# A change to a kernel

A Trainium2 kernel in Tile. Each change is traced through the code before it is run; then its result is given, and at the end why.

## The inputs

From the reference program:

~~~python
kernel_name = 'mk_sandwich_d1_jaxref_r8_993c89'
~~~

The reference program's inputs, by name, type and shape:

~~~text
L0_attn_hidden_states: float32 [32, 256, 128]
L0_attn_encoder_hidden_states: float32 [1, 256, 128]
L0_attn_scorer_logits: float32 [1, 256]
L0_attn_ln1_g: float32 [128]
L0_attn_ln1_b: float32 [128]
L0_attn_c_attn_w: float32 [128, 384]
L0_attn_c_attn_b: float32 [384]
L0_attn_attn_proj_w: float32 [128, 128]
L0_attn_attn_proj_b: float32 [128]
L0_attn_lnx_g: float32 [128]
L0_attn_lnx_b: float32 [128]
L0_attn_q_attn_w: float32 [128, 128]
L0_attn_q_attn_b: float32 [128]
L0_attn_x_kv_w: float32 [128, 256]
L0_attn_x_kv_b: float32 [256]
L0_attn_x_proj_w: float32 [128, 128]
L0_attn_x_proj_b: float32 [128]
L0_attn_ln2_g: float32 [128]
L0_attn_ln2_b: float32 [128]
L0_attn_fc_w: float32 [128, 512]
L0_attn_fc_b: float32 [512]
L0_attn_mlp_proj_w: float32 [512, 128]
L0_attn_mlp_proj_b: float32 [128]
L0_ffn_gate_w: float32 [128, 8]
L0_ffn_gate_b: float32 [8]
L0_ffn_sw1: float32 [1, 128, 256]
L0_ffn_sb1: float32 [1, 256]
L0_ffn_sw2: float32 [1, 128, 128]
L0_ffn_sb2: float32 [1, 128]
L0_ffn_rw1: float32 [8, 128, 256]
L0_ffn_rb1: float32 [8, 256]
L0_ffn_rw2: float32 [8, 128, 128]
L0_ffn_rb2: float32 [8, 128]
~~~

## The kernel

This version passes the check below. Parts that the changes do not touch are left out, as marked.

~~~python
from contextlib import ExitStack
import concourse.bass as bass
import concourse.tile as tile
from concourse import mybir
from concourse._compat import with_exitstack
from concourse.masks import make_identity
F32 = mybir.dt.float32
BF16 = mybir.dt.bfloat16
AF = mybir.ActivationFunctionType
ALU = mybir.AluOpType
AX = mybir.AxisListType
PSUM = bass.MemoryType.PSUM
P = 128
D = 128
S = 256
NH = 16
HD = 8
NG = 4
NJ = 4
FF = 512
NE = 8
EPS = 1e-5
SCALE = HD ** -0.5
NEG = -1e30
LAG = 13
V_BUFS = 4
QK_BUFS = 4
AHEAD = 7
COLS = ["ln1_g", "ln1_b", "lnx_g", "lnx_b", "ln2_g", "ln2_b", "bq", "bk", "bqx", "bkx", "bv", "bvx"]
C_FC = len(COLS)
C_B1 = C_FC + FF // P
NCOL = C_B1 + 2 * (NE + 1)
R_BO, R_BOX, R_BM, R_SC = 0, D, 2 * D, 3 * D
R_GB = R_SC + S
NROW = R_GB + NE
@with_exitstack
def transformer_moe_kernel(ctx: ExitStack, tc: tile.TileContext, ins, out: bass.AP):
    nc = tc.nc
    x_in = ins["x"]
    NT = x_in.shape[0] // P
    NB = NT // 2
    const = ctx.enter_context(tc.tile_pool(name="const", bufs=1))
    h_all = const.tile([P, NT, D], F32, name="h_all")
    xv = x_in.rearrange("(n p) d -> p n d", p=P)
# ... lines 45 to 61 stand in the diff
    def row(at, n):
        return rows[:, at : at + n]
    ident = const.tile([P, P], F32, name="ident")
    make_identity(nc, ident)
    ident_b = const.tile([P, P], BF16, name="ident_b")
# ... lines 67 to 122 stand in the diff
        mv = pool.tile([P, n, 2], F32, tag=f"mv{tag}", name="mv")
        for i, s in enumerate(srcs):
            nc.vector.bn_stats(st[:, i, :], s)
            nc.vector.bn_aggr(mv[:, i, :], st[:, i, :])
        return mv
    def rsqrt(pool, mv, mul, add, tag):
        n = mv.shape[1]
        r = pool.tile([P, n], F32, tag=f"r{tag}", name="r")
        nc.gpsimd.tensor_scalar(r, mv[:, :, 1], mul, add, ALU.mult, ALU.add)
        nc.gpsimd.tensor_tensor(r, r, nhalf[:, 0:n], ALU.pow)
        return r
    def normed(dst, src, mv, r, i):
        nc.vector.tensor_scalar(dst, src, mv[:, i, 0:1], r[:, i : i + 1], ALU.subtract, ALU.mult)
    with ExitStack() as actx:
        wk = actx.enter_context(tc.tile_pool(name="wk", bufs=3))
# ... lines 138 to 144 stand in the diff
                nc.tensor.transpose(pt[:, i * P : (i + 1) * P], s, ident)
            n = len(srcs) * P
            if g is None:
# ... lines 148 to 188 stand in the diff
            return t.rearrange("p s (j x) -> p s j x", x=41)[:, :, :, 0:n]
        def values(w, xT, dst):
            pv = bank("pv")
            for t in range(2):
                nc.tensor.matmul(pv[:, t * D : (t + 1) * D], lhsT=xT[:, t * P : (t + 1) * P], rhs=w,
                                 start=True, stop=True)
# ... lines 195 to 222 stand in the diff
            held[key] = x
        def give(key, x):
            assert held.pop(key) is x
        class Attention:
            def __init__(self, b, cross):
                self.b, self.cross = b, cross
                self.hs = [h_all[:, 2 * b + t, :] for t in range(2)]
                self.ms, self.mp, self.wts, self.avs, self.done = {}, {}, {}, {}, 0
# ... lines 231 to 236 stand in the diff
                    mv = moments(wk, self.hs, "a")
                    r = rsqrt(wk, mv, 1.0, EPS, "a")
                    for t in range(2):
                        normed(self.xn[:, t, :], self.hs[t], mv, r, t)
                else:
                    xs = [self.x[:, t, :] for t in range(2)]
                    mv = moments(wk, xs, "a")
                    r1 = rsqrt(wk, mv, 1.0, EPS, "a")
                    r2 = rsqrt(wk, mv, 1.0 + EPS, EPS * EPS, "b")
# ... lines 246 to 253 stand in the diff
                transposed([self.xn[:, 0, :], self.xn[:, 1, :]], c_of[n + "_g"], c_of[n + "_b"], self.xT)
            def projections(self):
# ... lines 256 to 274 stand in the diff
                for qb in range(2):
                    n = 4 if qb == 0 and not self.cross else 2
                    out += [(qb, range(j, j + n), gp) for j in range(0, NJ, n) for gp in range(2)]
                return out
            def maxima(self, qb, js, gp):
                nk = S if qb else (P + 2 if self.cross else P)
                n = len(js)
                if qb not in self.ms:
                    self.ms[qb] = wl.tile([P, NG, NJ], F32, tag="m", name="m")
                m = self.ms[qb]
                work, tiles = {}, []
                for g in (2 * gp, 2 * gp + 1):
                    st = slice(32 * g, 32 * g + 32)
                    t3 = bank("sc")[:, 0 : n * nk].rearrange("p (c k) -> p c k", k=nk)
                    tiles.append((g, t3))
                    todo = [(nk, t3[:, c, :], self.qs[st, j, qb * P : qb * P + P], self.kr[st, j, part, 0:nk],
                             (c, part) == (0, 0)) for c, j in enumerate(js) for part in range(3)]
                    for a in range(5 if self.cross and not qb else 4):
                        k0 = qb * P + 32 * a
                        w = min(32, nk - k0)
                        todo.append((n * w, t3[:, :, k0 : k0 + w], eye_q[self.cross][st, a, :],
                                     tri_q[st, 0:w].unsqueeze(1).to_broadcast([32, n, w]), False))
                    work[g] = todo
                def after():
                    for g, t3 in tiles:
                        nc.vector.tensor_reduce(m[:, g, js[0] : js[0] + n], t3, AX.X, ALU.max, negate=True)
                return work, after
            def split(self, qb):
                m = self.ms[qb]
                mp = self.mp[qb] = mps[self.cross, qb, self.b % 2]
                r = wk.tile([P, NG, NJ], F32, tag="mr", name="mr")
                for i in range(3):
                    p = mp[:, :, NJ * i : NJ * i + NJ]
                    nc.gpsimd.tensor_copy(p, m if i == 0 else r)
                    if i < 2:
                        nc.gpsimd.tensor_tensor(r, m if i == 0 else r, p, ALU.subtract)
            def turned_maxima(self, qb):
                if qb == 0:
                    self.mT = wl.tile([P, S], BF16, tag="mT", name="mT")
                pt = ps.tile([P, P], BF16, tag="ps", name="pt_m")
                nc.tensor.transpose(pt, self.mp[qb].rearrange("p g r -> p (g r)"), ident_b)
                nc.scalar.copy(self.mT[:, qb * P : qb * P + P], pt)
            def key_halves(self):
                out = []
                for kb in range(2):
                    n = 4 if kb and not self.cross else 2
                    out += [(kb, range(j, j + n), gp) for j in range(0, NJ, n) for gp in range(2)]
                return out
            def queries(self, kb):
                q0 = 0 if kb == 0 else (P - 2 if self.cross else P)
                return q0, S - q0
            def weights(self, kb, js, gp):
# ... lines 327 to 329 left out
                for g in (2 * gp, 2 * gp + 1):
                    st = slice(32 * g, 32 * g + 32)
                    t = bank("st")[:, 0 : n * nq]
                    t3 = t.rearrange("p (c q) -> p c q", q=nq)
                    tiles.append((g, t))
                    todo = []
                    for c, j in enumerate(js):
                        for part in range(3):
                            todo.append((nq, t3[:, c, :], self.kr[st, j, part, kb * P : kb * P + P],
                                         self.qs[st, j, q0:S], (c, part) == (0, 0)))
                        todo.append((nq, t3[:, c, :], pick[st, j, :], self.mT[st, q0:S], False))
                    for a in range(4):
                        at = 32 * a - (2 if self.cross and kb == 0 else 0)
                        skip = max(0, -at)
# ... lines 344 to 359 left out
            def weighted(self, qb):
                av = bank("av")[:, 0:S].rearrange("p (h q) -> p h q", h=2)
                todo = []
                for kb in range(2):
                    at, _ = self.queries(kb)
# ... lines 365 to 379 left out
            def back(self):
                pa = bank("pa").rearrange("p (t h r) -> p t h r", t=2, h=2)
                for t in range(2):
                    for h in range(2):
                        nc.tensor.transpose(pa[:, t, h, :], self.avs[t][:, h, :], ident)
                rec = wk.tile([P, 2, 2, NG, 2], F32, tag="rec", name="rec")
                self.a = wk.tile([P, 2, NG, NJ, HD], F32, tag="a", name="a")
                for t in range(2):
                    of = pa[:, t].rearrange("p h (s r) -> p h s r", r=32)[:, :, :, 0:18].rearrange(
                        "p h s (j x) -> p h s j x", x=9)
                    nc.vector.reciprocal(rec[:, t], of[:, :, :, :, HD])
                    nc.vector.tensor_tensor(self.a[:, t].rearrange("p s (h j) d -> p h s j d", h=2), of[:, :, :, :, 0:HD],
                                            rec[:, t].unsqueeze(4).to_broadcast([P, 2, NG, 2, HD]), ALU.mult)
            def turned_back(self):
                pt = bank("pt_a")
                for t in range(2):
                    nc.tensor.transpose(pt[:, t * P : t * P + P],
                                        self.a[:, t].rearrange("p s j d -> p (s j d)"), ident)
                self.aT = wk.tile([P, S], F32, tag="aT", name="aT")
                nc.scalar.copy(self.aT, pt[:, 0:S])
            def joined(self):
                po = bank("po")
                for t in range(2):
                    nc.tensor.matmul(po[:, t * D : t * D + D], lhsT=self.aT[:, t * P : t * P + P],
                                     rhs=wox if self.cross else wo, start=True, stop=True)
                nc.vector.tensor_tensor(h_all[:, 2 * self.b : 2 * self.b + 2, :],
                                        po[:, 0 : 2 * D].rearrange("p (t d) -> p t d", t=2),
                                        h_all[:, 2 * self.b : 2 * self.b + 2, :], ALU.add)
        def issue(*works):
            todo = {}
            for w in works:
                for g, t in w.items():
                    todo.setdefault(g, []).extend(t)
            done = dict.fromkeys(todo, 0)
            while todo:
                g = min(todo, key=lambda g: done[g])
                cost, dst, lhsT, rhs, start = todo[g].pop(0)
                done[g] += cost + 8
                nc.tensor.matmul(dst, lhsT=lhsT, rhs=rhs, start=start, stop=False, skip_group_check=True)
                if not todo[g]:
                    del todo[g]
        pairs = [(Attention(b, False), Attention(b, True)) for b in range(NB)]
        extra, filled = {}, {}
        def on(step, f, *args):
            extra.setdefault(step, []).append((f, args))
        def full(step, cost, f, *args):
            e = step + step % 2
            if filled.get(e, 0) + cost > 1.9 and filled.get(e + 2, 0) < filled.get(e, 0):
                e += 2
            filled[e] = filled.get(e, 0) + cost
            on(e, f, *args)
            return e
        by_query, by_key, first, free = {}, {}, {}, {}
        at = begun = ended = 0
        cross = True
        while ended < NB:
            ready = ended < begun and first[ended] <= at
            cross = begun == NB or (ready and not cross) or begun - ended == AHEAD
            if cross:
                x = pairs[ended][1]
                at = max(at, first[ended])
                ended += 1
            else:
                x = pairs[begun][0]
                begun += 1
            at = max(at, *(free.get((x.cross, what, x.b % n), at) for what, n in (("qk", QK_BUFS), ("v", V_BUFS))))
            at += at % 2
            halves, keys = x.query_halves(), x.key_halves()
            s = at
            at += len(halves)
# ... lines 450 to 455 stand in the diff
            if not x.cross:
                full(e + 2, 0.55, x.values)
            for i, h in enumerate(halves):
                by_query[s + i] = (x, h)
            for qb in range(2):
                last = s + max(i for i, h in enumerate(halves) if h[0] == qb)
                on(last + 1, x.split, qb)
                e = full(last + 3, 0.13, x.turned_maxima, qb)
                assert e < s + LAG
            for i, h in enumerate(keys):
                by_key[s + LAG + i] = (x, h)
            end = s + LAG + len(keys)
            free[x.cross, "qk", x.b % QK_BUFS] = end + 14
            half = end if x.cross else s + LAG + sum(h[0] == 0 for h in keys)
            e = full(half + 1, 1.2 if x.cross else 0.9, x.weighted, 0)
            e = full(max(e, end + 1), 1.8, x.weighted, 1)
            free[x.cross, "v", x.b % V_BUFS] = e + 12
            e = full(e + 2, 0.5, x.back)
# ... lines 474 to 479 stand in the diff
                works = []
                for t in (s, s + 1):
                    works += [x.maxima(*h) for x, h in [by_query[t]]] if t in by_query else []
                    works += [x.weights(*h) for x, h in [by_key[t]]] if t in by_key else []
                issue(*[w for w, _ in works])
                for _, after in works:
                    after()
                for f, args in sorted(extra.get(s, []) + extra.get(s + 1, []),
                                      key=lambda e: e[0].__name__ == "weighted"):
                    f(*args)
# ... lines 490 to 503 stand in the diff
    nc.sync.dma_start(out=w1[:, NE, :], in_=ins["sw1"])
    nc.sync.dma_start(out=w2[:, 0:NE, :], in_=ins["rw2"].rearrange("e f d -> f e d"))
    nc.sync.dma_start(out=w2[:, NE, :], in_=ins["sw2"])
    xnT = h_all.rearrange("p n d -> p (n d)")
    lg = late.tile([P, NT, NE], F32, name="lg")
    CH = 4
    NCH = NT // CH
    cwp = late.tile([P, NT, 32], BF16, name="cwp")
    nc.gpsimd.memset(cwp, 0.0)
    nc.gpsimd.memset(cwp[:, :, 3 * NE : 3 * NE + 1], 1.0)
    rank = late.tile([P, NE], F32, name="rank")
    for e in range(NE):
        nc.gpsimd.memset(rank[:, e : e + 1], float(NE - e))
    sel_e = late.tile([P, NE], F32, name="sel_e")
    nc.vector.tensor_reduce(
        sel_e, ident.rearrange("p (t r) -> p r t", r=32)[:, 0:NE, :], AX.X, ALU.add)
    for i in range(1, 3):
        more = late.tile([P, NE], F32, name=f"sel_{i}")
        nc.vector.tensor_reduce(
            more, ident.rearrange("p (t r) -> p r t", r=32)[:, NE * i : NE * i + NE, :], AX.X, ALU.add)
        nc.vector.tensor_tensor(sel_e, sel_e, more, ALU.add)
    sel = late.tile([P, NE, P], BF16, name="sel")
    nc.vector.tensor_copy(sel, sel_e.unsqueeze(2).to_broadcast([P, NE, P]))
    bias2 = late.tile([P, D], F32, name="bias2")
    nc.gpsimd.memset(bias2, 0.0)
    for t in range(4):
        for i in range(3):
            at = 32 * t + NE * i
            nc.sync.dma_start(out=bias2[at : at + NE, :], in_=ins["rb2"])
        nc.sync.dma_start(out=bias2[32 * t + 3 * NE : 32 * t + 3 * NE + 1, :], in_=ins["sb2"])
    bias3 = late.tile([P, 3, D], BF16, name="bias3")
    def in_parts(eng, dst, src):
        for i in range(3):
            eng.tensor_copy(dst[i], src)
            if i < 2:
                eng.tensor_tensor(src, src, dst[i], ALU.subtract)
    in_parts(nc.gpsimd, [bias3[:, i, :] for i in range(3)], bias2)
    GC = 4
    def choose(pool, k):
        n = GC * CH
        t0 = k * n
        def big_t(name):
            return pool.tile([P, n, NE], F32, tag=name, name=name)
        def small_t(name):
            return pool.tile([P, n], F32, tag=name, name=name)
        def bc(a):
            return a.unsqueeze(2).to_broadcast([P, n, NE])
        rank_b = rank.unsqueeze(1).to_broadcast([P, n, NE])
        def first_of(src, mx, name):
            at = big_t(f"at{name}")
            nc.vector.tensor_tensor(at, src, bc(mx), ALU.is_equal)
            nc.vector.tensor_tensor(at, at, rank_b, ALU.mult)
            top = small_t(f"top{name}")
            nc.vector.tensor_reduce(top, at, AX.X, ALU.max)
            one = big_t(f"one{name}")
            nc.vector.tensor_tensor(one, at, bc(top), ALU.is_equal)
            return one
        l = lg[:, t0 : t0 + n, :]
        mx1 = small_t("mx1")
        nc.vector.tensor_reduce(mx1, l, AX.X, ALU.max)
# ... lines 564 to 586 stand in the diff
            nc.gpsimd.tensor_scalar(s, s, -1.0, None, ALU.mult)
            return s
        def tiles_of(t):
            return [t[:, i, :] for i in range(CH)]
        class Chunk:
            def __init__(self, c):
                self.c = c
                self.sl = slice(c * CH, c * CH + CH)
                self.hs = h_all[:, self.sl, :]
                self.xs = x_all[:, self.sl, :]
            def wide(self, name, bufs):
                return wk.tile([P, CH, D], F32, tag=name, name=name, bufs=bufs)
            def stats_in(self):
                mv = moments(wk, tiles_of(self.hs), "a")
                self.r = rsqrt(wk, mv, 1.0, EPS, "a")
                self.s = shift(mv, self.r, "a")
                self.xn = self.wide("xn", 2)
            def norm_in(self, i):
                nc.scalar.activation(self.xn[:, i, :], self.hs[:, i, :], AF.Identity,
                                     bias=self.s[:, i : i + 1], scale=self.r[:, i : i + 1])
            def residual(self):
                self.h3 = self.wide("h3", 6)
                nc.gpsimd.tensor_tensor(self.h3, self.hs, row(R_BM, D).unsqueeze(1).to_broadcast([P, CH, D]), ALU.add)
            def turned(self):
                pt = bank("pt")
                for i in range(CH):
                    nc.tensor.transpose(pt[:, i * P : (i + 1) * P], self.xn[:, i, :], ident)
                self.xT = wk.tile([P, CH * P], F32, tag="xT", name="xT")
                nc.scalar.activation(self.xT, pt, AF.Identity, bias=c_of["ln2_b"], scale=c_of["ln2_g"])
            def up(self, f):
                if f == 0:
                    self.g = gp_.tile([P, FF // P, CH * P], F32, tag="g", name="g")
                pf = bank("pf")
                nc.tensor.matmul(pf, lhsT=wfc[:, f * P : (f + 1) * P], rhs=self.xT, start=True, stop=True)
                nc.scalar.activation(self.g[:, f, :], pf, AF.Gelu_apprx_tanh, bias=col(C_FC + f))
            def down(self):
                po = bank("po").rearrange("p (i d) -> p i d", d=D)
                for i in range(CH):
                    for f in range(FF // P):
                        nc.tensor.matmul(po[:, i, :], lhsT=self.g[:, f, i * P : (i + 1) * P], rhs=wmlp[:, f, :],
                                         start=f == 0, stop=f == FF // P - 1)
                nc.vector.tensor_tensor(self.h3, po, self.h3, ALU.add)
                mv = moments(wk, tiles_of(self.h3), "b")
                self.r = rsqrt(wk, mv, 1.0, EPS, "b")
                self.s = shift(mv, self.r, "b")
            def norm_out(self, i):
                nc.scalar.activation(self.h3[:, i, :], self.h3[:, i, :], AF.Identity,
                                     bias=self.s[:, i : i + 1], scale=self.r[:, i : i + 1])
            def add(self):
                nc.gpsimd.tensor_tensor(self.xs, self.xs, self.h3, ALU.add)
            def stats_again(self):
                self.mv = moments(wk, tiles_of(self.xs), "c")
                self.r = rsqrt(wk, self.mv, 1.0, EPS, "c")
            def norm_again(self):
                self.xm = self.wide("xm", 2)
                for i in range(CH):
                    normed(self.xm[:, i, :], self.xs[:, i, :], self.mv, self.r, i)
            def turned_again(self):
                pt = bank("pt")
                for i in range(CH):
                    nc.tensor.transpose(pt[:, i * P : (i + 1) * P], self.xm[:, i, :], ident)
                nc.scalar.copy(xnT[:, self.c * CH * P : (self.c + 1) * CH * P], pt)
            def gate(self):
                pg = bank("pg")[:, 0 : CH * NE].rearrange("p (i e) -> p i e", e=NE)
                for i in range(CH):
                    t = self.c * CH + i
                    nc.tensor.matmul(pg[:, i, :], lhsT=xnT[:, t * P : (t + 1) * P], rhs=wgate, start=True, stop=True)
                nc.vector.tensor_tensor(
                    lg[:, self.sl, :], pg, row(R_GB, NE).unsqueeze(1).to_broadcast([P, CH, NE]), ALU.add)
        pieces = [(7, "norm_again"), (0, "stats_in")]
        for f in range(FF // P):
            pieces += [(3, "up", f), (1, "norm_in", f)]
        pieces += [(1, "residual"), (2, "turned"), (6, "stats_again"), (7, "turned_again")]
# ... lines 660 to 674 stand in the diff
    def experts(c):
        rhs = xnT[:, c * CH * P : (c + 1) * CH * P]
        pw = ps.tile([P, P], BF16, tag="ps", name="pw")
        nc.tensor.transpose(pw, cwp[:, c * CH : (c + 1) * CH, :].rearrange("p t r -> p (t r)"), ident_b)
        cwd = wk.tile([P, CH, P], BF16, tag="cwd", name="cwd")
        nc.vector.tensor_tensor(
            cwd, pw.unsqueeze(1).to_broadcast([P, CH, P]),
            div32.unsqueeze(2).to_broadcast([P, CH, P]), ALU.mult)
        h = hp.tile([P, NE + 1, CH * P], F32, tag="h", name="h")
        for e in range(NE + 1):
            pa = bank("pa")
            pb = bank("pb")
            nc.tensor.matmul(pa, lhsT=w1[:, e, 0:D], rhs=rhs, start=True, stop=True)
            nc.tensor.matmul(pb, lhsT=w1[:, e, D : 2 * D], rhs=rhs, start=True, stop=True)
            sa = wk.tile([P, CH * P], F32, tag="sa", name="sa")
            nc.scalar.activation(sa, pa, AF.Silu, bias=col(C_B1 + 2 * e))
            nc.vector.scalar_tensor_tensor(h[:, e, :], pb, col(C_B1 + 2 * e + 1), sa, ALU.add, ALU.mult)
            if e < NE:
                pc = bank("pc")
                nc.tensor.matmul(pc, lhsT=sel[:, e, :], rhs=cwd.rearrange("p t q -> p (t q)"),
                                 start=True, stop=True)
                nc.vector.tensor_tensor(h[:, e, :], h[:, e, :], pc, ALU.mult)
        yield
        po = bank("po").rearrange("p (i d) -> p i d", d=D)
        for i in range(CH):
            for e in range(NE + 1):
                nc.tensor.matmul(po[:, i, :], lhsT=h[:, e, i * P : (i + 1) * P], rhs=w2[:, e, :],
                                 start=e == 0, stop=False)
            for j in range(3):
                nc.tensor.matmul(po[:, i, :], lhsT=cwd[:, i, :], rhs=bias3[:, j, :], start=False, stop=j == 2)
        mv = moments(wk, [po[:, i, :] for i in range(CH)], "d")
        r = rsqrt(wk, mv, 1.0, EPS, "d")
        y = wk.tile([P, CH, D], F32, tag="y", name="y")
        for i in range(CH):
# ... lines 709 to 717 stand in the diff
def kernel(**inputs):
    import numpy as np
    import concourse.bacc as bacc
    from concourse.bass_utils import run_bass_kernel_spmd
    a = {k.replace("L0_attn_", "").replace("L0_ffn_", ""): np.asarray(v) for k, v in inputs.items()}
    shape = a["hidden_states"].shape
    def halves(b):
        return [b[..., i : i + P].reshape(-1, P) for i in range(0, b.shape[-1], P)]
    turn = np.arange(D).reshape(NG, NJ, HD).transpose(1, 0, 2).reshape(-1)
    turn_w = {"c_attn": 2, "q_attn": 1, "x_kv": 1}
    for n, k in turn_w.items():
        order = np.concatenate([i * D + turn for i in range(k)] + [np.arange(k * D, a[n + "_b"].shape[-1])])
# ... lines 730 to 732 left out
    named |= {"bq": qkv_b[0], "bk": qkv_b[1], "bqx": a["q_attn_b"].reshape(1, P), "bkx": kvx_b[0], "bv": qkv_b[2], "bvx": kvx_b[1]}
    packed = [named[n] for n in COLS] + halves(a["fc_b"])
    b1 = np.concatenate([a["rb1"], a["sb1"]])
    packed.append(b1.reshape(2 * (NE + 1), P))
    rows = [a["attn_proj_b"], a["x_proj_b"], a["mlp_proj_b"], a["scorer_logits"], a["gate_b"]]
    given = {
        "x": a["hidden_states"].reshape(-1, D),
        "enc": a["encoder_hidden_states"].reshape(-1, D),
        "cols": np.concatenate(packed).T,
        "rows": np.concatenate([r.reshape(-1) for r in rows]),
# ... lines 743 to 746 left out
    for n in ("c_attn_w", "attn_proj_w", "q_attn_w", "x_kv_w", "x_proj_w", "fc_w", "mlp_proj_w", "gate_w",
# ... lines 748 to 750 left out
    arrays, ins = {}, {}
    for name, v in given.items():
        v = np.ascontiguousarray(v)
        arrays[f"in_{name}_dram"] = v
        ins[name] = nc.dram_tensor(f"in_{name}_dram", v.shape, mybir.dt.from_np(v.dtype), kind="ExternalInput").ap()
    o = nc.dram_tensor("out_dram", given["x"].shape, F32, kind="ExternalOutput").ap()
    with tile.TileContext(nc) as tc:
        transformer_moe_kernel(tc, ins, o)
    r = run_bass_kernel_spmd(nc, [arrays], core_ids=[0])
    return r.results[0]["out_dram"].reshape(shape)
~~~

## The check

Each version is built for the chip and then run in the instruction-level simulator with its race detector on. The run must end, and the outputs must be finite and agree with the reference within bounds. A version can fail by a data race, a semaphore race, a deadlock, NaN or inf, wrong values, a read of memory that it has not written, or a refusal by the build. The simulator fills memory that was never written with NaN and refuses most reads of bytes that still belong to an earlier tile. Tile gives a tile its slot at its first write; tiles of one tag take their slots in the order in which the code first writes them, while other ready work may be reordered; a deadlock over slots is found when the kernel is built. The race detector takes semaphore waits and drains, with what follows from them, as order. Queue order serves between TensorE's matmuls and transposes, except in the row-tile case below; on another engine it does not order a compute instruction's write after an earlier compute instruction's read, whatever the distance. It also counts as data races, when nothing orders them, two engines on one PSUM bank and 32-partition quadrant, reads included; two matmuls from different row tiles of one tiling mode into one bank and quadrant; and two Pool instructions in which different Q7 cores both read or both write the same 16 partitions, the cores being counted from each operand's start partition. A wait on an engine's compute instruction covers its earlier compute instructions. Most reads of SBUF or PSUM bytes last written under another tensor's name are refused, padding included.

## Change 1, to the kernel above

~~~diff
--- before.py
+++ after.py
@@ -45,17 +45,17 @@
     cols = const.tile([P, NCOL], F32, name="cols")
     nc.scalar.dma_start(out=cols, in_=ins["cols"])
     rows = const.tile([P, NROW], F32, name="rows")
-    nc.scalar.dma_start(out=rows, in_=ins["rows"].partition_broadcast(P))
     def weight(name, shape, src, eng):
         t = const.tile(shape, F32, name=name)
         eng.dma_start(out=t, in_=src)
         return t
-    wqkv = weight("wqkv", [P, 3 * D], ins["c_attn_w"], nc.sync)
+    wqkv = weight("wqkv", [P, 3 * D], ins["c_attn_w"], nc.scalar)
+    nc.scalar.dma_start(out=rows, in_=ins["rows"].partition_broadcast(P))
+    wo = weight("wo", [P, D], ins["attn_proj_w"], nc.scalar)
+    wox = weight("wox", [P, D], ins["x_proj_w"], nc.scalar)
     wkvx = weight("wkvx", [P, 2 * D], ins["x_kv_w"], nc.scalar)
     enc = weight("enc", [P, 2, D], ins["enc"].rearrange("(n p) d -> p n d", p=P), nc.scalar)
-    wo = weight("wo", [P, D], ins["attn_proj_w"], nc.sync)
     wqx = weight("wqx", [P, D], ins["q_attn_w"], nc.scalar)
-    wox = weight("wox", [P, D], ins["x_proj_w"], nc.sync)
     def col(i):
         return cols[:, i : i + 1]
     c_of = {n: col(i) for i, n in enumerate(COLS)}
@@ -67,56 +67,70 @@
     make_identity(nc, ident_b)
     nhalf = const.tile([P, 4], F32, name="nhalf")
     nc.gpsimd.memset(nhalf, -0.5)
-    def in_strips(name, shape, fill, *selects):
-        t = const.tile([P] + shape, BF16, name=name)
-        s = t[0:32]
-        nc.gpsimd.memset(s, fill)
-        for cmp, value, base, pattern, mult in selects:
-            nc.gpsimd.affine_select(out=s, in_=s, compare_op=cmp, fill=value, base=base, pattern=pattern,
-                                    channel_multiplier=mult)
-        for g in range(1, NG):
-            nc.scalar.dma_start(out=t[32 * g : 32 * g + 32], in_=s)
-        return t
-    eye = in_strips("eye", [4, P], 0.0, (ALU.not_equal, 1.0, 0, [[32, 4], [-1, P]], 1))
-    eye_q = {False: eye,
-             True: in_strips("eye_q", [5, P], 0.0, (ALU.not_equal, 1.0, -2, [[32, 5], [-1, P]], 1))}
-    tri_q = in_strips("tri_q", [32], 0.0, (ALU.is_ge, NEG, 0, [[-1, 32]], 1))
-    tri_k = in_strips("tri_k", [32], 0.0, (ALU.is_ge, NEG, 0, [[1, 32]], -1))
-    see = {cross: (ALU.is_ge, NEG, 24 + 2 * cross, [[1, S]], -8) for cross in (False, True)}
-    q_spare = {False: in_strips("q_spare", [S], 0.0, see[False]),
-               True: in_strips("q_spare_x", [S], 0.0, see[True], (ALU.not_equal, 1.0, -3, [[0, S]], 1))}
-    k_spare = in_strips("k_spare", [S], 1.0, (ALU.is_ge, 0.0, 24, [[1, S]], -8),
-                        (ALU.is_ge, 0.0, 7, [[-1, S]], 8), (ALU.not_equal, 0.0, -3, [[0, S]], 1))
+    strips = const.tile([P, 4 + 5, P], BF16, name="strips")
+    tris = const.tile([P, 2, 32], BF16, name="tris")
+    eye = strips[:, 0:4, :]
+    eye_q = {False: eye, True: strips[:, 4:9, :]}
+    tri_q, tri_k = tris[:, 0, :], tris[:, 1, :]
+    q_spare = {cross: const.tile([HD, S], BF16, name=f"q_spare{int(cross)}") for cross in (False, True)}
+    k_spare = const.tile([HD, 3, S], BF16, name="k_spare")
     parts = const.tile([1, 3, S], BF16, name="parts")
-    left = const.tile([1, S], F32, name="left")
-    nc.vector.tensor_scalar(left, rows[0:1, R_SC : R_SC + S], -3e38, None, ALU.max)
-    for i in range(3):
-        nc.vector.tensor_copy(parts[:, i, :], left)
-        if i < 2:
-            nc.vector.tensor_tensor(left, left, parts[:, i, :], ALU.subtract)
     mod32 = const.tile([P, 3 * NJ], F32, name="mod32")
-    nc.vector.tensor_reduce(
-        mod32, ident.rearrange("p (t r) -> p r t", r=32)[:, 0 : 3 * NJ, :], AX.X, ALU.add)
     div32 = const.tile([P, 4], F32, name="div32")
-    nc.vector.tensor_reduce(div32, ident.rearrange("p (t r) -> p t r", r=32), AX.X, ALU.add)
-    pick_j = const.tile([P, NJ], F32, name="pick_j")
-    nc.vector.tensor_reduce(pick_j, mod32.rearrange("p (t j) -> p j t", j=NJ), AX.X, ALU.add)
     pick = const.tile([P, NJ, P], BF16, name="pick")
-    nc.vector.tensor_copy(pick, pick_j.unsqueeze(2).to_broadcast([P, NJ, P]))
+    def spares():
+        for cross, t in q_spare.items():
+            nc.gpsimd.memset(t, 0.0)
+            nc.gpsimd.affine_select(out=t, in_=t, compare_op=ALU.is_ge, fill=NEG, base=2 * cross,
+                                    pattern=[[1, S]], channel_multiplier=-32)
+        nc.gpsimd.memset(q_spare[True][0:1], 1.0)
+        nc.gpsimd.memset(k_spare, 0.0)
+        first = k_spare[:, 0, :]
+        nc.gpsimd.memset(first, 1.0)
+        nc.gpsimd.affine_select(out=first, in_=first, compare_op=ALU.is_ge, fill=0.0, base=0,
+                                pattern=[[1, S]], channel_multiplier=-32)
+        nc.gpsimd.affine_select(out=first, in_=first, compare_op=ALU.is_ge, fill=0.0, base=31,
+                                pattern=[[-1, S]], channel_multiplier=32)
+    def diagonals():
+        nc.gpsimd.memset(strips[0:32], 0.0)
+        nc.gpsimd.memset(tris[0:32], 0.0)
+        for t, n, base in ((eye, 4, 0), (eye_q[True], 5, -2)):
+            nc.gpsimd.affine_select(out=t[0:32], in_=t[0:32], compare_op=ALU.not_equal, fill=1.0, base=base,
+                                    pattern=[[32, n], [-1, P]], channel_multiplier=1)
+        for t, m in ((tri_q, 1), (tri_k, -1)):
+            nc.gpsimd.affine_select(out=t[0:32], in_=t[0:32], compare_op=ALU.is_ge, fill=NEG, base=0,
+                                    pattern=[[-m, 32]], channel_multiplier=m)
+        for t in (strips, tris):
+            for g in range(1, NG):
+                nc.scalar.dma_start(out=t[32 * g : 32 * g + 32], in_=t[0:32])
+    def logit_parts():
+        left = const.tile([1, S], F32, name="left")
+        nc.vector.tensor_scalar(left, rows[0:1, R_SC : R_SC + S], -3e38, None, ALU.max)
+        for i in range(3):
+            nc.vector.tensor_copy(parts[:, i, :], left)
+            if i < 2:
+                nc.vector.tensor_tensor(left, left, parts[:, i, :], ALU.subtract)
+    def picks():
+        nc.vector.tensor_reduce(
+            mod32, ident.rearrange("p (t r) -> p r t", r=32)[:, 0 : 3 * NJ, :], AX.X, ALU.add)
+        nc.vector.tensor_reduce(div32, ident.rearrange("p (t r) -> p t r", r=32), AX.X, ALU.add)
+        pick_j = const.tile([P, NJ], F32, name="pick_j")
+        nc.vector.tensor_reduce(pick_j, mod32.rearrange("p (t j) -> p j t", j=NJ), AX.X, ALU.add)
+        nc.vector.tensor_copy(pick, pick_j.unsqueeze(2).to_broadcast([P, NJ, P]))
     bqs = const.tile([P, 2], F32, name="bqs")
     nc.vector.tensor_scalar(bqs[:, 0:1], c_of["bq"], SCALE, None, ALU.mult)
     nc.vector.tensor_scalar(bqs[:, 1:2], c_of["bqx"], SCALE, None, ALU.mult)
     ps = ctx.enter_context(tc.tile_pool(name="ps", bufs=8, space=PSUM))
     def bank(name):
         return ps.tile([P, 512], F32, tag="ps", name=name)
-    out_bias = {}
-    for cross, name, w, at in ((False, "bv", wo, R_BO), (True, "bvx", wox, R_BOX)):
-        wide = const.tile([P, P], F32, name=f"{name}_wide")
-        nc.vector.tensor_copy(wide, c_of[name].to_broadcast([P, P]))
-        pb = bank("pb")
-        nc.tensor.matmul(pb[:, 0:D], lhsT=wide, rhs=w, start=True, stop=True)
-        t = out_bias[cross] = const.tile([P, D], F32, name=f"{name}_out")
-        nc.vector.tensor_tensor(t, pb[:, 0:D], row(at, D), ALU.add)
+    out_bias = {cross: const.tile([P, 1, D], F32, name=f"out_bias{int(cross)}") for cross in (False, True)}
+    def out_biases():
+        for cross, name, w, at in ((False, "bv", wo, R_BO), (True, "bvx", wox, R_BOX)):
+            wide = const.tile([P, P], F32, name=f"{name}_wide")
+            nc.vector.tensor_copy(wide, c_of[name].to_broadcast([P, P]))
+            pb = bank("pb")
+            nc.tensor.matmul(pb[:, 0:D], lhsT=wide, rhs=w, start=True, stop=True)
+            nc.vector.tensor_tensor(out_bias[cross][:, 0, :], pb[:, 0:D], row(at, D), ALU.add)
     def moments(pool, srcs, tag):
         n = len(srcs)
         st = pool.tile([P, n, 6], F32, tag=f"st{tag}", name="st")
@@ -138,7 +152,7 @@
         wl = actx.enter_context(tc.tile_pool(name="wl", bufs=5))
         wtp = actx.enter_context(tc.tile_pool(name="wtp", bufs=22))
         kx = actx.enter_context(tc.tile_pool(name="kx", bufs=1))
-        dram = actx.enter_context(tc.tile_pool(name="dram", bufs=3, space=bass.MemoryType.DRAM))
+        dram = actx.enter_context(tc.tile_pool(name="dram", bufs=1, space=bass.MemoryType.DRAM))
         def transposed(srcs, g, b, dst):
             pt = bank("pt_x")
             for i, s in enumerate(srcs):
@@ -148,41 +162,49 @@
                 nc.scalar.copy(dst, pt[:, 0:n])
             else:
                 nc.scalar.activation(dst, pt[:, 0:n], AF.Identity, bias=b, scale=g)
+        def query_rows(name):
+            return dram.tile([NJ, 32, 4, S], BF16, name=name)
+        def key_rows(name):
+            return dram.tile([NJ, 32, 4, 3, S], BF16, name=name)
+        q_rows = {cross: [query_rows(f"q{int(cross)}{i}") for i in range(QK_BUFS)] for cross in (False, True)}
+        k_rows = [key_rows(f"k{i}") for i in range(QK_BUFS)]
+        kx_rows = key_rows("kx")
+        def fill_spare(d, src):
+            n = len(src.shape) - 1
+            if n == 1:
+                to = d.rearrange("c (g d) i t -> d (c g) i t", d=HD)[:, :, 3, :]
+                nc.sync.dma_start(out=to, in_=src.unsqueeze(1).to_broadcast([HD, NJ * NG, S]))
+            else:
+                to = d.rearrange("c (g d) i j t -> d (c g) i (j t)", d=HD)[:, :, 3, :]
+                nc.sync.dma_start(out=to, in_=src.rearrange("d j t -> d (j t)").unsqueeze(1).to_broadcast([HD, NJ * NG, 3 * S]))
         def projected(*todo):
             n = len(todo)
             pq = bank("pq")
-            for i, (w, xT, _, _) in enumerate(todo):
+            for i, (w, xT, _, _, _) in enumerate(todo):
                 nc.tensor.matmul(pq[:, i * S : i * S + S], lhsT=w, rhs=xT, start=True, stop=True)
             x = wk.tile([P, n, S], F32, tag="qk", name="qk", bufs=2)
-            for i, (_, _, bias, scale) in enumerate(todo):
+            for i, (_, _, bias, scale, _) in enumerate(todo):
                 nc.scalar.activation(x[:, i, :], pq[:, i * S : i * S + S], AF.Identity, bias=bias, scale=scale)
             p = wk.tile([P, n, 3, S], BF16, tag="qkp", name="qkp", bufs=2)
             nc.gpsimd.tensor_copy(p[:, :, 0, :], x)
             nc.gpsimd.tensor_tensor(x, x, p[:, :, 0, :], ALU.subtract)
             nc.gpsimd.tensor_copy(p[:, :, 1, :], x)
             nc.gpsimd.tensor_tensor(p[:, :, 2, :], x, p[:, :, 1, :], ALU.subtract)
-            d = dram.tile([32, NJ, n, 3, S], BF16, tag="qkd", name="qkd")
-            for c in range(NJ):
-                nc.sync.dma_start(out=d[:, c], in_=p[32 * c : 32 * c + 32])
-            return d
+            for i, (_, _, _, _, d) in enumerate(todo):
+                if len(d.shape) == 4:
+                    nc.sync.dma_start(out=d.rearrange("c m i t -> (c m) i t")[:, 0:3, :], in_=p[:, i])
+                else:
+                    nc.sync.dma_start(
+                        out=d.rearrange("c m i j t -> (c m) i (j t)")[:, 0:3, :],
+                        in_=p[:, i].rearrange("p j t -> p (j t)").unsqueeze(1).to_broadcast([P, 3, 3 * S]))
         def load_queries(t, d):
-            for i in range(3):
-                nc.sync.dma_start(out=t[i::4], in_=d[:, :, 0, i, :])
-        def load_keys(t, d, i_k):
-            for i in range(3):
-                nc.sync.dma_start(out=t[i::4].rearrange("m c j t -> m c (j t)"), in_=d[:, :, i_k].rearrange("m c j t -> m c (j t)"))
-        def query_strips(name, cross):
-            t = kx.tile([P, NJ, S], BF16, name=name)
-            nc.vector.tensor_copy(t, q_spare[cross].unsqueeze(1).to_broadcast([P, NJ, S]))
-            return t
-        def key_strips(name):
-            t = kx.tile([P, NJ, 3, S], BF16, name=name)
-            nc.vector.memset(t, 0.0)
-            nc.vector.tensor_copy(t[:, :, 0, :], k_spare.unsqueeze(1).to_broadcast([P, NJ, S]))
-            return t
-        qs = {cross: [query_strips(f"qs{int(cross)}{i}", cross) for i in range(QK_BUFS)]
+            nc.sync.dma_start(out=t, in_=d.rearrange("c m i t -> (m i) c t"))
+        def load_keys(t, d):
+            nc.sync.dma_start(out=t.rearrange("p c j t -> p c (j t)"), in_=d.rearrange("c m i j t -> (m i) c (j t)"))
+        qs = {cross: [kx.tile([P, NJ, S], BF16, name=f"qs{int(cross)}{i}") for i in range(QK_BUFS)]
               for cross in (False, True)}
-        krs = [key_strips(f"kr{i}") for i in range(QK_BUFS)]
+        krs = [kx.tile([P, NJ, 3, S], BF16, name=f"kr{i}") for i in range(QK_BUFS)]
+        krx = kx.tile([P, NJ, 3, S], BF16, name="krx")
         WINDOW = (0, 32, 82, 114)
         VW = 164
         def of_heads(t, n):
@@ -195,28 +217,34 @@
             for t in range(2):
                 nc.scalar.copy(of_heads(dst[:, t], HD),
                                pv[:, t * D : (t + 1) * D].rearrange("p (s j d) -> p s j d", j=NJ, d=HD))
-        v_pads = []
-        for i in range(V_BUFS + 1):
-            t = kx.tile([P, 2, NG, VW], F32, name=f"vpad{i}")
+        v_pads = [kx.tile([P, 2, NG, VW], F32, name=f"vpad{i}") for i in range(V_BUFS)]
+        v_cross = kx.tile([P, 2, NG, VW], F32, name="vpadx")
+        def value_frame(t):
             nc.vector.memset(t, 0.0)
             for kb in range(2):
                 nc.vector.memset(of_heads(t[:, kb], HD + 1)[:, :, :, HD : HD + 1], 1.0)
-            v_pads.append(t)
-        v_cross = v_pads.pop()
         mps = {}
         for cross in (False, True):
             for qb in range(2):
                 for i in range(2):
-                    t = mps[cross, qb, i] = kx.tile([P, NG, 32], BF16, name=f"mparts{int(cross)}{qb}{i}")
-                    nc.gpsimd.memset(t, 0.0)
-        encT = wk.tile([P, S], F32, tag="xT", name="encT")
-        transposed([enc[:, 0, :], enc[:, 1, :]], None, None, encT)
-        krx = key_strips("krx")
-        for g in range(NG):
-            for c in range(NJ):
-                nc.scalar.dma_start(out=krx[32 * g + 3 : 32 * g + 4, c], in_=parts)
-        load_keys(krx, projected((wkvx[:, 0:D], encT, c_of["bkx"], 1.0)), 0)
-        values(wkvx[:, D : 2 * D], encT, v_cross)
+                    mps[cross, qb, i] = kx.tile([P, NG, 32], BF16, name=f"mparts{int(cross)}{qb}{i}")
+        def max_frames(cross):
+            for qb in range(2):
+                for i in range(2):
+                    nc.gpsimd.memset(mps[cross, qb, i], 0.0)
+        encT = kx.tile([P, S], F32, name="encT")
+        def encoder_rows():
+            fill_spare(kx_rows, k_spare)
+            to = kx_rows.rearrange("c (g d) i j t -> d (c g) i (j t)", d=HD)[0:1, :, 3, :]
+            nc.sync.dma_start(out=to, in_=parts.rearrange("d j t -> d (j t)").unsqueeze(1).to_broadcast([1, NJ * NG, 3 * S]))
+        def encoder_turned():
+            transposed([enc[:, 0, :], enc[:, 1, :]], None, None, encT)
+        def encoder_keys():
+            projected((wkvx[:, 0:D], encT, c_of["bkx"], 1.0, kx_rows))
+            load_keys(krx, kx_rows)
+        def encoder_values():
+            value_frame(v_cross)
+            values(wkvx[:, D : 2 * D], encT, v_cross)
         held = {}
         def take(key, x):
             assert key not in held, key
@@ -231,6 +259,11 @@
             def load(self):
                 self.x = wl.tile([P, 2, D], F32, tag="x", name="x")
                 nc.sync.dma_start(out=self.x, in_=xv[:, 2 * self.b : 2 * self.b + 2, :])
+            def spares(self):
+                i = self.b % QK_BUFS
+                fill_spare(q_rows[self.cross][i], q_spare[self.cross])
+                if not self.cross:
+                    fill_spare(k_rows[i], k_spare)
             def normed_in(self):
                 self.xn = wk.tile([P, 2, D], F32, tag="xn", name="xn")
                 if self.cross:
@@ -246,8 +279,9 @@
                     for t in range(2):
                         normed(self.xn[:, t, :], xs[t], mv, r2, t)
                         normed(self.hs[t], xs[t], mv, r1, t)
-                for t in range(2):
-                    nc.gpsimd.tensor_tensor(self.hs[t], self.hs[t], out_bias[self.cross], ALU.add)
+            def biased(self):
+                h = h_all[:, 2 * self.b : 2 * self.b + 2, :]
+                nc.gpsimd.tensor_tensor(h, h, out_bias[self.cross].to_broadcast([P, 2, D]), ALU.add)
             def turned(self):
                 self.xT = wk.tile([P, S], F32, tag="xT", name="xT")
                 n = "lnx" if self.cross else "ln1"
@@ -256,19 +290,23 @@
                 i = self.b % QK_BUFS
                 take(("qs", self.cross, i), self)
                 self.qs = qs[self.cross][i]
+                dq = q_rows[self.cross][i]
                 if self.cross:
-                    load_queries(self.qs, projected((wqx, self.xT, bqs[:, 1:2], SCALE)))
+                    projected((wqx, self.xT, bqs[:, 1:2], SCALE, dq))
+                    load_queries(self.qs, dq)
                     self.kr, self.vp = krx, v_cross
                     return
                 take(("kr", i), self)
                 self.kr = krs[i]
-                d = projected((wqkv[:, 0:D], self.xT, bqs[:, 0:1], SCALE),
-                              (wqkv[:, D : 2 * D], self.xT, c_of["bk"], 1.0))
-                load_queries(self.qs, d)
-                load_keys(self.kr, d, 1)
+                projected((wqkv[:, 0:D], self.xT, bqs[:, 0:1], SCALE, dq),
+                          (wqkv[:, D : 2 * D], self.xT, c_of["bk"], 1.0, k_rows[i]))
+                load_queries(self.qs, dq)
+                load_keys(self.kr, k_rows[i])
             def values(self):
                 take(("v", self.b % V_BUFS), self)
                 self.vp = v_pads[self.b % V_BUFS]
+                if self.b < V_BUFS:
+                    value_frame(self.vp)
                 values(wqkv[:, 2 * D : 3 * D], self.xT, self.vp)
             def query_halves(self):
                 out = []
@@ -450,6 +488,9 @@
             if not x.cross:
                 on(s - 22, x.load)
             on(s - 18, x.normed_in)
+            if x.b < QK_BUFS:
+                on(s - 17, x.spares)
+            on(s - 2, x.biased)
             e = full(s - 14, 0.35, x.turned)
             e = full(e + 2, 0.5 if x.cross else 0.9, x.projections)
             assert e <= s - 8, (e, s)
@@ -474,6 +515,17 @@
             e = full(e + 2, 0.25, x.turned_back)
             e = full(e + 2, 0.6, x.joined)
             first[x.b] = e + 20
+        on(-17, spares)
+        on(-15, diagonals)
+        on(-13, max_frames, False)
+        on(-11, picks)
+        on(-9, out_biases)
+        full(-5, 0.5, encoder_turned)
+        on(-5, logit_parts)
+        on(-4, encoder_rows)
+        full(-2, 0.5, encoder_keys)
+        full(0, 0.5, encoder_values)
+        on(2, max_frames, True)
         with tc.manual_schedule(engines={mybir.EngineType.PE}):
             s = min(extra) // 2 * 2 - 1
             while s <= max(extra):
@@ -490,14 +542,14 @@
                 s += 2
     late = ctx.enter_context(tc.tile_pool(name="late", bufs=1))
     x_all = late.tile([P, NT, D], F32, name="x_all")
+    wfc = late.tile([P, FF], F32, name="wfc")
+    nc.sync.dma_start(out=wfc, in_=ins["fc_w"])
+    wmlp = late.tile([P, FF // P, D], F32, name="wmlp")
+    nc.sync.dma_start(out=wmlp, in_=ins["mlp_proj_w"].rearrange("(c p) d -> p c d", p=P))
+    wgate = late.tile([P, NE], F32, name="wgate")
+    nc.sync.dma_start(out=wgate, in_=ins["gate_w"])
     for i in range(0, NT, 8):
         nc.sync.dma_start(out=x_all[:, i : i + 8, :], in_=xv[:, i : i + 8, :])
-    wfc = late.tile([P, FF], F32, name="wfc")
-    nc.scalar.dma_start(out=wfc, in_=ins["fc_w"])
-    wmlp = late.tile([P, FF // P, D], F32, name="wmlp")
-    nc.scalar.dma_start(out=wmlp, in_=ins["mlp_proj_w"].rearrange("(c p) d -> p c d", p=P))
-    wgate = late.tile([P, NE], F32, name="wgate")
-    nc.scalar.dma_start(out=wgate, in_=ins["gate_w"])
     w1 = late.tile([P, NE + 1, 2 * D], F32, name="w1")
     w2 = late.tile([P, NE + 1, D], F32, name="w2")
     nc.sync.dma_start(out=w1[:, 0:NE, :], in_=ins["rw1"].rearrange("e d f -> d e f"))
@@ -564,23 +616,28 @@
         pr = big_t("pr")
         nc.vector.tensor_tensor(pr, l, bc(mx1), ALU.subtract)
         nc.scalar.activation(pr, pr, AF.Exp)
+        yield
         den = small_t("den")
         nc.vector.tensor_reduce(den, pr, AX.X, ALU.add)
         nc.vector.reciprocal(den, den)
         nc.vector.tensor_tensor(pr, pr, bc(den), ALU.mult)
+        yield
         one1 = first_of(l, mx1, "1")
+        yield
         rest = big_t("rest")
         nc.vector.scalar_tensor_tensor(rest, one1, NEG, l, ALU.mult, ALU.add)
         mx2 = small_t("mx2")
         nc.vector.tensor_reduce(mx2, rest, AX.X, ALU.max)
+        yield
         one2 = first_of(rest, mx2, "2")
         nc.vector.tensor_tensor(one1, one1, one2, ALU.add)
         nc.vector.tensor_tensor(pr, pr, one1, ALU.mult)
+        yield
         in_parts(nc.vector, [cwp[:, t0 : t0 + n, NE * i : NE * i + NE] for i in range(3)], pr)
+    ch_ = ctx.enter_context(tc.tile_pool(name="choose", bufs=1))
     with ExitStack() as mctx:
         wk = mctx.enter_context(tc.tile_pool(name="wkm", bufs=3))
         gp_ = mctx.enter_context(tc.tile_pool(name="gelu", bufs=3))
-        ch_ = mctx.enter_context(tc.tile_pool(name="choose", bufs=1))
         def shift(mv, r, tag):
             s = wk.tile([P, CH], F32, tag=f"s{tag}", name="s")
             nc.gpsimd.tensor_tensor(s, mv[:, :, 0], r, ALU.mult)
@@ -660,15 +717,15 @@
         pieces += [(5, "norm_out", i) for i in range(CH)]
         pieces += [(5, "add"), (4, "down"), (8, "gate")]
         chunks = [Chunk(c) for c in range(NCH)]
+        chosen = [choose(ch_, k) for k in range(NCH // GC)]
         E = mybir.EngineType
         with tc.manual_schedule(engines={E.PE, E.Activation, E.DVE, E.Pool}):
             for s in range(NCH + 8):
                 for at, piece, *args in pieces:
                     if 0 <= s - at < NCH:
                         getattr(chunks[s - at], piece)(*args)
-                c = s - 8
-                if c >= 0 and c % GC == GC - 1:
-                    choose(ch_, c // GC)
+                if s >= GC + 8:
+                    next(chosen[0], None)
     hp = ctx.enter_context(tc.tile_pool(name="hp", bufs=2))
     wk = ctx.enter_context(tc.tile_pool(name="wke", bufs=3))
     ov = out.rearrange("(n p) d -> p n d", p=P)
@@ -709,9 +766,14 @@
             normed(y[:, i, :], po[:, i, :], mv, r, i)
         nc.gpsimd.tensor_tensor(y, y, x_all[:, c * CH : (c + 1) * CH, :], ALU.add)
         nc.sync.dma_start(out=ov[:, c * CH : (c + 1) * CH, :], in_=y)
+    for _ in chosen[0]:
+        pass
     running, c = [], 0
     while c < NCH or running:
         if c < NCH:
+            if c % GC == 1 and c // GC + 1 < NCH // GC:
+                for _ in chosen[c // GC + 1]:
+                    pass
             running.append(experts(c))
             c += 1
         running = [s for s in running if next(s, "end") != "end"]
~~~

### Trace

1. Hunks in order.
 - Weight loads move to the scalar queue; `rows` is loaded after `wqkv`.
 - `in_strips` tiles become `strips` [128,9,128], `tris`, `q_spare` [8,256] for each of the two kinds, and `k_spare` [8,3,256]. Their fills move into `spares`, `diagonals`, `logit_parts` and `picks`.
 - `out_bias` becomes [P,1,D], written by `out_biases`.
 - The DRAM pool gets bufs=1 with named tiles `q_rows`, `k_rows` and `kx_rows`. `fill_spare` is added, and `projected`, `load_queries` and `load_keys` are rewritten.
 - `value_frame`, `max_frames` and four encoder functions are deferred.
 - `Attention` gains `spares` and `biased`; `projections` and `values` change.
 - The step table gains `on(s - 17, x.spares)`, `on(s - 2, x.biased)`, and eleven entries after the planning loop.
 - The late weights move queue and place. `choose` becomes a generator and `ch_` moves outward. The last hunk drains the generators.

2. Row layout. A projection partition is 32c+8g+d, and m=8g+d. `q_rows` is [4,32,4,256], and `"c m i t -> (m i) c t"` puts row (m,i) on partition 4m+i = 32g+4d+i. The old code used `t[i::4]`, which is the same partition. The merge (c m) has strides 32·4·S and 4·S, so it is legal. In `fill_spare`, (c g) has strides 128S and 32S with 4 values of g, so it merges too. The query store is [128,3,256] on both sides. The key store is [128,3,768] from a broadcast source, and the Trainium skill's DMA page ("DMA: Bandwidth & Descriptors") permits a source to repeat. The SBUF sides change partition only in dim 0. The layout holds.

3. Do the spare values still agree? The old query predicate at r=4d+3 is 24+2·cross+t-8(4d+3) = t+2·cross-32d. The new one is base `2 * cross`, multiplier -32, which is equal. The key bounds become t-32d>=0 and 31+32d-t>=0, and both match. The old code zeroed key row d=0, whereas the new one leaves ones at t=0..31. For self attention the query row d=0 is 0 everywhere (t>=0 always keeps 0), so the product is 0. For cross attention the query row is 1.0 and the key row in `kx_rows` is replaced by `parts` for all 16 (c,g). This difference is harmless.

4. Are all bytes of a DRAM tile written before `load_queries`? Indices 0:3 come from `projected`, and index 3 comes from `x.spares` at s-17. Projections are planned at or after s-12, so the DRAM row order is right. For `kx_rows`, the step -4 entry `encoder_rows` comes before `encoder_keys` at -2. `logit_parts` at -5 precedes `encoder_rows`, because the trip s=-5 runs `extra[-5]` and then `extra[-4]`. The destination is covered; the source of `x.spares` remains to be checked.

5. Who writes `q_spare` and `k_spare`, and when? The only writers are in the free function `spares`: `nc.gpsimd.memset(t, 0.0)` and the lines after it. The readers are `fill_spare(q_rows[self.cross][i], q_spare[self.cross])`, `fill_spare(k_rows[i], k_spare)` and, in `encoder_rows`, `fill_spare(kx_rows, k_spare)`.
 First trip of the planning loop: begun=ended=0, so `ready` is False, and `begun - ended == AHEAD` is false as well. Hence cross=False and x=pairs[0][0]. `free` is empty, so at=0; at%2=0; s=0. `on(s - 22, x.load)` goes to -22, `on(s - 18, x.normed_in)` to -18, and, since x.b=0<4, `on(s - 17, x.spares)` to -17.
 The line `on(-17, spares)` stands after `first[x.b] = e + 20`, dedented out of the `while`. It is therefore appended after every entry of the loop, giving `extra[-17]` = [x.spares of b=0, spares].

6. Does the issuing loop reorder those two? min(extra) is -22, so s starts at -22//2*2-1 = -23 and takes -23, -21, -19, -17. The trip s=-17 forms `extra.get(-17) + extra.get(-16)`. `sorted` uses the key `e[0].__name__ == "weighted"`, which is False for both functions, and a Python sort is stable. `x.spares` is called first.
 That call issues the DMA from `q_spare[False]` into `q_rows[False][0]` and the DMA from `k_spare` into `k_rows[0]`. No earlier step writes either tile: trips -23 to -19 hold `x.load`, `x.normed_in` and nothing that names them. The memsets come later in program order, so dependency tracking makes them writes after the read and cannot place them in front of it.

7. Could something else supply the bytes, or could the read go unused? Both tiles are named, each in `const` with bufs=1, and have no initial write. `load_queries` for b=0 moves index 3 of every (m,i) group into `self.qs`, which feeds every score matmul of strip 32g. The bytes are consumed, and the read itself is already of unwritten memory.
 A middle pair, b=1, has `at` advanced past 0, so its entry is later than -17 and follows the writer. Cross objects start later still. The fault is confined to b=0, and it occurs on every schedule.

8. Remaining deferred pieces. `diagonals` (-15), `picks` (-11) and `max_frames(False)` (-13) precede score work at step 0. `out_biases` (-9) precedes `biased` at -2. `value_frame` runs before `values` for b<4, and `v_cross` is framed inside `encoder_values` at 0, before any cross pair. `max_frames(True)` at 2 precedes the first cross split, since `first[0]` lies beyond the end of pair 0's self attention. `strips` rows 32..127 come from three copies. These close.

9. `choose`. Chunk 3's `gate` runs at s=11, and `next(chosen[0])` begins at s=12. It is drained before `experts`. At c=1 `chosen[1]` runs whole, before chunk 4 reads `cwp`. The bufs=1 tags are never shared by two open generators, and `ch_` now outlives `mctx`, as the later calls need. No fault here.

10. Weighing. The layout, values and late phase hold. The one fault is met at the first work on the spare rows: the fill for pair 0 is traced before `spares` writes its source. Its likely form is a refused or NaN-filled read of `q_spare[False]`. NaN in the scores would only be a consequence of that read. The forecast is a read of memory never written.

Verdict before the run: it reads memory that it has not written, or goes out of bounds (chance of passing: 4 in 100).

### Result

The version read memory that it had not written, or went out of bounds.

~~~text
RuntimeError: Attempt to read data for sbuf tensor q_spare0_89 (id: 20) accessed memory that's uninitialized
~~~

## Trying a fix

Steps 5 and 6 found this fault: `q_spare0_89` is `q_spare[False]`, read at -17 by `x.spares` of pair 0 ahead of its memset. The repair can call the free `spares` in an earlier trip; -19 does so regardless of the order in which entries are appended.

~~~diff
--- before.py
+++ after.py
@@ -516,5 +516,5 @@
             e = full(e + 2, 0.6, x.joined)
             first[x.b] = e + 20
-        on(-17, spares)
+        on(-19, spares)
         on(-15, diagonals)
         on(-13, max_frames, False)
~~~

The trip s=-19 now writes both `q_spare` tiles and `k_spare` before trip -17 copies them, so each DMA waits for its source. The smallest key stays -22, `filled` is untouched, and no tile or slot is added. Pair 1 fills at -11, and the encoder fill comes at -4. The remaining risk is a fault hidden by the early stop, such as a race or wrong values in the new DRAM row layout; the trace found none. Chance of passing: 87 in 100.

The patched version passed the check.

The run confirms that calling the free `spares` in trip -19 ends the unwritten read, and that nothing it hid fails the check; the patched version was not run on a chip. The patch cures the fault and adds no wait beyond the ones that the fills need. The fills stay deferred; they only come before pair 0's `normed_in` in code order.

## Why change 1 failed

The deciding rule comes from the code: the order of calls fixes which write a read can depend on. Dependency tracking keeps a later memset behind the read and cannot supply a missing write. Before the change, `in_strips` filled each spare tile where it was allocated, ahead of every reader.

A chip would likely be harmed (not run). The DMA would copy whatever SBUF held into the spare rows of `q_rows[False][0]` and `k_rows[0]`. These feed the self-attention score matmuls of pair 0, and of any later pair with the same `self.b % QK_BUFS`, because the spare rows are filled only for `x.b < QK_BUFS`.

The trace in hindsight. The forecast was right, and by the real cause. Steps 5 and 6 decided it, and they hold.

Step 7's "confined to b=0" is true only of the unwritten read: the bad spare rows would also reach later pairs that reuse `q_rows[False][0]` and `k_rows[0]`. Its "every score matmul" is too wide: the matmuls that add the triangle masks or the turned maxima do not read `self.qs`. Step 1 also errs in a detail: `logit_parts` and `picks` fill `parts` and the `pick` tiles, which `in_strips` never made. Neither slip touches the cause.

The result settles step 10's "refused or NaN-filled" as a refusal. The patched version, which differs only in the step number of `spares`, shows that the layout, spare values, deferred encoder pieces and `choose` generators closed in steps 2, 3, 4, 8 and 9 pass the check together.

To carry over. When setup code is moved into a step table, check that each producer is called before its first consumer. Where the two fall in one trip of the issuing loop, list the entries in the order they are appended and run the pairing of steps and the sort by hand.
